# A change to a kernel

A Trainium2 kernel in Tile for eight cores. Each change is traced through the code before it is run; then its result is given, and at the end why.

## The inputs

From the reference program:

~~~python
kernel_name = 'mk_xattn_ffn_d1_seqx_r4_4c352e'
~~~

The reference program's inputs, by name, type and shape, before any split over the cores:

~~~text
x: bfloat16 [4, 512, 512]
ctx_1024: bfloat16 [4, 512, 256]
L0_xattn_Wq: bfloat16 [128, 256]
L0_xattn_bq: bfloat16 [128]
L0_xattn_Wk: bfloat16 [128, 256]
L0_xattn_bk: bfloat16 [128]
L0_ffn_W_up: bfloat16 [512, 512]
L0_ffn_W_down: bfloat16 [512, 512]
L0_ffn_W_gate: bfloat16 [8, 512]
L0_ffn_W_expert: bfloat16 [512, 512]
~~~

## The kernel

This version passes the check below.

~~~python
import concourse.bass as bass
import concourse.tile as tile
from concourse import mybir
from concourse.libnrt import (
    PhysicalAddress,
    get_dma_mask_from_physical,
    logical_to_physical_core_id,
)
BF = mybir.dt.bfloat16
F32 = mybir.dt.float32
ACTF = mybir.ActivationFunctionType
ALU = mybir.AluOpType
AX = mybir.AxisListType
ENG = mybir.EngineType
EPS = 1e-5
def input_shard_spec():
    return {
        "x": (("core_a", "core_b"), "hbm", None),
        "ctx_1024": (("core_a", "core_b"), None, None),
    }
def kernel(tc, ins, outs):
    nc = tc.nc
    ins = {k: v[tuple(slice(None) for _ in v.shape)] for k, v in ins.items()}
    x, ctx = ins["x"], ins["ctx_1024"]
    wq, wk = ins["L0_xattn_Wq"], ins["L0_xattn_Wk"]
    bq, bk = ins["L0_xattn_bq"], ins["L0_xattn_bk"]
    w_up, w_down = ins["L0_ffn_W_up"], ins["L0_ffn_W_down"]
    w_gate, w_exp = ins["L0_ffn_W_gate"], ins["L0_ffn_W_expert"]
    out = outs[0][:, :, :]
    with (
        tc.sbuf_pool(name="work", bufs=1) as wp,
        tc.psum_pool(name="ps_tp", bufs=1) as ptp,
        tc.psum_pool(name="ps_mm", bufs=3) as pmm,
    ):
        PIECES = [(0, 0, 256), (0, 256, 256), (1, 0, 256), (1, 256, 256)]
        recv = [wp.tile([128, 8, n], BF, name=f"recv{i}") for i, (_, _, n) in enumerate(PIECES)]
        osb = wp.tile([128, 2, 512], BF, name="osb")
        ctx_s = wp.tile([128, 4, 256], BF, name="ctx_s")
        ctx_v = ctx[0].rearrange("(t p) c -> p t c", p=128)
        wqk_s = wp.tile([128, 2, 256], BF, name="wqk_s")
        bqk_r = wp.tile([1, 2, 128], BF, name="bqk_r")
        x_s = wp.tile([128, 2, 512], BF, name="x_s")
        wup_s = wp.tile([128, 4, 512], BF, name="wup_s")
        wdn_s = wp.tile([128, 4, 512], BF, name="wdn_s")
        wex_s = wp.tile([128, 4, 512], BF, name="wex_s")
        wg_s = wp.tile([8, 512], BF, name="wg_s")
        ident = wp.tile([128, 128], BF, name="ident")
        warm = wp.tile([128, 512], BF, name="warm")
        nones = wp.tile([128, 128], BF, name="nones")
        one = wp.tile([1, 1], BF, name="one")
        epst = wp.tile([128, 1], F32, name="epst")
        with tc.collective(
            replica_groups=[list(range(8))], shared_outs=[r[:] for r in recv], sems=2 * len(PIECES)
        ) as cc:
          with tc.manual_schedule(engines={ENG.PE, ENG.DVE, ENG.Activation, ENG.Pool}):
            nc.sync.dma_start(out=ctx_s[:, 0:2, :], in_=ctx_v[:, 0:2, :])
            nc.sync.dma_start(out=ctx_s[:, 2:4, :], in_=ctx_v[:, 2:4, :])
            nc.sync.dma_start(out=wqk_s[:, 0, :], in_=wq)
            nc.sync.dma_start(out=wqk_s[:, 1, :], in_=wk)
            nc.sync.dma_start(out=x_s[:], in_=x[0].rearrange("(t p) d -> p t d", p=128))
            nc.sync.dma_start(out=bqk_r[:, 0, :], in_=bq.rearrange("(o p) -> o p", o=1))
            nc.sync.dma_start(out=bqk_r[:, 1, :], in_=bk.rearrange("(o p) -> o p", o=1))
            nc.sync.dma_start(out=wup_s[:], in_=w_up.rearrange("(t p) d -> p t d", p=128))
            nc.sync.dma_start(out=wdn_s[:], in_=w_down.rearrange("(t p) d -> p t d", p=128))
            nc.sync.dma_start(out=wex_s[:], in_=w_exp.rearrange("(t p) d -> p t d", p=128))
            nc.sync.dma_start(out=wg_s[:], in_=w_gate)
            nc.scalar.preload_act_table_set("natural_log_exp_and_others")
            nc.vector.memset(warm[:], 0.0)
            nc.vector.memset(nones[:], -1.0 / 512.0)
            nc.vector.memset(one[:], 1.0)
            nc.vector.memset(epst[:], EPS)
            nc.gpsimd.memset(ident[:], 0.0)
            nc.gpsimd.affine_select(
                out=ident[:], in_=ident[:], compare_op=ALU.not_equal,
                fill=1.0, base=0, pattern=[[-1, 128]], channel_multiplier=1,
            )
            idn = ident[:]
            def fill(n):
                wps = pmm.tile([128, 512], F32, name="wps", tag="mm")
                for i in range(n):
                    nc.tensor.matmul(wps[:], lhsT=warm[:, 0:128], rhs=warm[:], start=True, stop=True)
            fill(4)
            ctxT = wp.tile([128, 2, 512], BF, name="ctxT")
            ctxT_p = [ptp.tile([128, 512], BF, name="ctxT_p", tag="ab"[i]) for i in range(2)]
            wqkT_p = ptp.tile([128, 2, 2, 128], BF, name="wqkT_p", tag="c")
            wqkT = wp.tile([128, 2, 2, 128], BF, name="wqkT")
            for t in range(4):
                for cb in range(2):
                    nc.tensor.transpose(ctxT_p[cb][:, t * 128:(t + 1) * 128],
                                        ctx_s[:, t, cb * 128:(cb + 1) * 128], idn)
            for w in range(2):
                for cb in range(2):
                    nc.tensor.transpose(wqkT_p[:, w, cb, :], wqk_s[:, w, cb * 128:(cb + 1) * 128], idn)
            nc.vector.tensor_copy(ctxT[:, 0, :], ctxT_p[0][:])
            nc.scalar.copy(ctxT[:, 1, :], ctxT_p[1][:])
            nc.vector.tensor_copy(wqkT[:], wqkT_p[:])
            fill(1)
            b_p = ptp.tile([128, 2], F32, name="b_p", tag="sm")
            bqk = wp.tile([128, 2], F32, name="bqk")
            st6 = wp.tile([128, 2, 6], F32, name="st6")
            mv = wp.tile([128, 2, 2], F32, name="mv")
            ln1 = wp.tile([128, 2], F32, name="ln1")
            r1 = wp.tile([128, 2], F32, name="r1")
            xn = wp.tile([128, 2, 512], BF, name="xn")
            QT = wp.tile([128, 512], BF, name="QT")
            KT = wp.tile([128, 512], BF, name="KT")
            def proj(w, h, pool, tag):
                p = pool.tile([128, 256], F32, name="qk_p", tag=tag)
                for cb in range(2):
                    nc.tensor.matmul(p[:], lhsT=wqkT[:, w, cb, :], rhs=ctxT[:, cb, h * 256:(h + 1) * 256],
                                     start=cb == 0, stop=cb == 1)
                return p
            for w in range(2):
                nc.tensor.matmul(b_p[:, w:w + 1], lhsT=bqk_r[:, w, :], rhs=one[:],
                                 start=w == 0, stop=w == 1, skip_group_check=True)
            k0 = proj(1, 0, ptp, "d")
            k1 = proj(1, 1, pmm, "mm")
            q0 = proj(0, 0, pmm, "mm")
            q1 = proj(0, 1, pmm, "mm")
            nc.vector.bn_stats(st6[:, 0, :], x_s[:, 0, :])
            nc.vector.tensor_copy(bqk[:], b_p[:])
            nc.vector.tensor_scalar(KT[:, 0:256], k0[:], bqk[:, 1:2], None, op0=ALU.add)
            nc.scalar.activation(KT[:, 256:512], k1[:], ACTF.Identity, bias=bqk[:, 1:2])
            nc.vector.tensor_scalar(QT[:, 0:256], q0[:], bqk[:, 0:1], None, op0=ALU.add)
            nc.scalar.activation(QT[:, 256:512], q1[:], ACTF.Identity, bias=bqk[:, 0:1])
            nc.vector.bn_stats(st6[:, 1, :], x_s[:, 1, :])
            for t in range(2):
                nc.vector.bn_aggr(mv[:, t, :], st6[:, t, :])
            PT = wp.tile([128, 4, 4, 128], BF, name="PT")
            e_ps, pes, rss = {}, {}, {}
            def qk(q):
                e_ps[q] = pmm.tile([128, 512], F32, name="e_p", tag="mm")
                nc.tensor.matmul(e_ps[q][:], lhsT=QT[:, q * 128:(q + 1) * 128], rhs=KT[:], start=True, stop=True)
            def rowmax_exp(q):
                nmax = wp.tile([128, 1], F32, name="nmax", bufs=4)
                nc.vector.reduce_max(nmax[:], e_ps[q][:], axis=AX.X, negate=True)
                pes[q] = wp.tile([128, 512], BF, name="pe", bufs=4)
                rss[q] = wp.tile([128, 1], F32, name="ssum", bufs=4)
                nc.scalar.activation(pes[q][:], e_ps[q][:], ACTF.Exp, bias=nmax[:], accum_out=rss[q][:])
            def p_tr(q, p):
                for nb in range(4):
                    nc.tensor.transpose(p[:, nb, :], pes[q][:, nb * 128:(nb + 1) * 128], idn)
            xnT = wp.tile([128, 4, 256], BF, name="xnT")
            xsT = wp.tile([128, 4, 256], BF, name="xsT")
            def xT(src, name):
                p = ptp.tile([128, 4, 256], BF, name=name, tag="a")
                for kb in range(4):
                    for t in range(2):
                        nc.tensor.transpose(p[:, kb, t * 128:(t + 1) * 128], src[:, t, kb * 128:(kb + 1) * 128], idn)
                return p
            wupT = wp.tile([128, 4, 512], BF, name="wupT")
            wdnT = wp.tile([128, 4, 512], BF, name="wdnT")
            def wT(ws, h, tag):
                p = ptp.tile([128, 2, 512], BF, name="wT_p", tag=tag)
                for j in range(2):
                    for ot in range(4):
                        nc.tensor.transpose(p[:, j, ot * 128:(ot + 1) * 128],
                                            ws[:, ot, (h * 2 + j) * 128:(h * 2 + j + 1) * 128], idn)
                return p
            x1T = wp.tile([128, 4, 256], BF, name="x1T")
            x1c = wp.tile([128, 4, 256], BF, name="x1c")
            mub = wp.tile([128, 256], BF, name="mub")
            xps = {}
            def attn(q):
                xps[q] = pmm.tile([128, 256], F32, name="x1_ps", tag="mm")
                for nb in range(4):
                    nc.tensor.matmul(xps[q][:], lhsT=PT[:, q, nb, :], rhs=xnT[:, nb, :], start=nb == 0, stop=nb == 3)
            def resid(q):
                rs = wp.tile([128, 1], F32, name="rs", bufs=4)
                nc.vector.reciprocal(rs[:], rss[q][:])
                nc.vector.scalar_tensor_tensor(x1T[:, q, :], xps[q][:], rs[:], xsT[:, q, :],
                                               op0=ALU.mult, op1=ALU.add)
            def negmean(q):
                nc.tensor.matmul(mu_p[:], lhsT=nones[:], rhs=x1T[:, q, :], start=q == 0, stop=q == 3)
            xsT_p = xT(x_s, "xsT_p")
            nc.scalar.copy(xsT[:], xsT_p[:])
            qk(0)
            qk(1)
            nc.scalar.activation(ln1[:], mv[:, :, 1], ACTF.Ln, bias=epst[:])
            nc.scalar.activation(r1[:], ln1[:], ACTF.Exp, scale=-0.5)
            rowmax_exp(0)
            qk(2)
            wup0 = wT(wup_s, 0, "b")
            rowmax_exp(1)
            for t in range(2):
                nc.vector.tensor_scalar(xn[:, t, :], x_s[:, t, :], mv[:, t, 0:1], r1[:, t:t + 1],
                                        op0=ALU.subtract, op1=ALU.mult)
            pt0 = ptp.tile([128, 4, 128], BF, name="pt0", tag="c")
            p_tr(0, pt0)
            qk(3)
            xnT_p = xT(xn, "xnT_p")
            pt1 = ptp.tile([128, 4, 128], BF, name="pt1", tag="sm")
            p_tr(1, pt1)
            nc.scalar.copy(PT[:, 0, :, :], pt0[:])
            rowmax_exp(2)
            wup1 = wT(wup_s, 1, "d")
            rowmax_exp(3)
            nc.vector.tensor_copy(xnT[:], xnT_p[:])
            nc.vector.tensor_copy(PT[:, 1, :, :], pt1[:])
            pt2 = ptp.tile([128, 4, 128], BF, name="pt2", tag="c")
            p_tr(2, pt2)
            nc.scalar.copy(PT[:, 2, :, :], pt2[:])
            attn(0)
            pt3 = ptp.tile([128, 4, 128], BF, name="pt3", tag="sm")
            p_tr(3, pt3)
            nc.scalar.copy(PT[:, 3, :, :], pt3[:])
            resid(0)
            attn(1)
            nc.scalar.copy(wupT[:, 0:2, :], wup0[:])
            resid(1)
            attn(2)
            resid(2)
            attn(3)
            nc.scalar.copy(wupT[:, 2:4, :], wup1[:])
            wgT_p = ptp.tile([128, 4, 8], BF, name="wgT_p", tag="c")
            for kb in range(4):
                nc.tensor.transpose(wgT_p[:, kb, :], wg_s[:, kb * 128:(kb + 1) * 128], ident[0:8, 0:8])
            wgT = wp.tile([128, 4, 8], BF, name="wgT")
            nc.vector.tensor_copy(wgT[:], wgT_p[:])
            mu_p = ptp.tile([128, 256], F32, name="mu_p", tag="sm")
            x1_p = ptp.tile([128, 2, 512], BF, name="x1_p", tag="a")
            def x1_tr(q):
                for t in range(2):
                    nc.tensor.transpose(x1_p[:, t, q * 128:(q + 1) * 128], x1T[:, q, t * 128:(t + 1) * 128], idn)
            for q in range(2):
                negmean(q)
                x1_tr(q)
            wdn0 = wT(wdn_s, 0, "b")
            nc.scalar.copy(wdnT[:, 0:2, :], wdn0[:])
            negmean(2)
            x1_tr(2)
            resid(3)
            negmean(3)
            x1_tr(3)
            nc.vector.tensor_tensor(x1c[:, :, 0:128], x1T[:, :, 0:128],
                                    mu_p[:, 0:128].unsqueeze(1).to_broadcast([128, 4, 128]), op=ALU.add)
            wdn1 = wT(wdn_s, 1, "d")
            nc.scalar.copy(mub[:, 128:256], mu_p[:, 128:256])
            g = wp.tile([128, 2, 4, 128], BF, name="g")
            x1s = wp.tile([128, 2, 512], BF, name="x1s")
            t1 = wp.tile([128, 2, 512], F32, name="t1")
            s6 = wp.tile([128, 2, 6], F32, name="s6")
            m2 = wp.tile([128, 2, 2], F32, name="m2")
            l2 = wp.tile([128, 2], F32, name="l2")
            r2 = wp.tile([128, 2], F32, name="r2")
            top = wp.tile([128, 2, 8], F32, name="top")
            df = wp.tile([128, 2, 2], F32, name="df")
            pr = wp.tile([128, 2, 2], F32, name="pr")
            prs = wp.tile([128, 2], F32, name="prs")
            pri = wp.tile([128, 2], F32, name="pri")
            rw = wp.tile([128, 2, 2], F32, name="rw")
            rws = wp.tile([128, 2], F32, name="rws")
            sc = wp.tile([128, 2], F32, name="sc")
            def ln2(t):
                nc.vector.bn_stats(s6[:, t, :], x1_p[:, t, :])
                nc.vector.bn_aggr(m2[:, t, :], s6[:, t, :])
                nc.scalar.activation(l2[:, t:t + 1], m2[:, t, 1:2], ACTF.Ln, bias=epst[:])
                nc.scalar.activation(r2[:, t:t + 1], l2[:, t:t + 1], ACTF.Exp, scale=-0.5)
            def gate_logits(t):
                lg_p = ptp.tile([128, 8], F32, name="lg_p", tag="c")
                for kb in range(4):
                    nc.tensor.matmul(lg_p[:], lhsT=x1c[:, kb, t * 128:(t + 1) * 128], rhs=wgT[:, kb, :],
                                     start=kb == 0, stop=kb == 3)
                nc.vector.max(top[:, t, :], lg_p[:])
                nc.vector.tensor_scalar(df[:, t, :], top[:, t, 0:2], top[:, t, 0:1], None, op0=ALU.subtract)
                nc.scalar.activation(pr[:, t, :], df[:, t, :], ACTF.Exp, scale=r2[:, t:t + 1],
                                     accum_out=prs[:, t:t + 1])
            def gate_weights(t):
                nc.vector.reciprocal(pri[:, t:t + 1], prs[:, t:t + 1])
                nc.vector.tensor_scalar(rw[:, t, :], pr[:, t, :], pri[:, t:t + 1], 0.0, op0=ALU.mult, op1=ALU.add,
                                        accum_out=rws[:, t:t + 1])
                nc.vector.tensor_tensor(sc[:, t:t + 1], rws[:, t:t + 1], r2[:, t:t + 1], op=ALU.mult)
            def up(t):
                lt = slice(t * 128, (t + 1) * 128)
                z_p = pmm.tile([128, 4, 128], F32, name="z_p", tag="mm")
                for ob in range(4):
                    for kb in range(4):
                        nc.tensor.matmul(z_p[:, ob, :], lhsT=wupT[:, kb, ob * 128:(ob + 1) * 128],
                                         rhs=x1c[:, kb, lt], start=kb == 0, stop=kb == 3)
                nc.scalar.activation(g[:, t, :, :], z_p[:], ACTF.Relu)
            ex_ps, dn_ps = {}, {}
            def expert(i):
                t, c0, n = PIECES[i]
                ex_ps[i] = pmm.tile([128, n], F32, name="ex_p", tag="mm")
                for kb in range(4):
                    nc.tensor.matmul(ex_ps[i][:], lhsT=x1c[:, kb, t * 128:(t + 1) * 128], rhs=wex_s[:, kb, c0:c0 + n],
                                     start=kb == 0, stop=kb == 3)
            def down(i):
                t, c0, n = PIECES[i]
                dn_ps[i] = ptp.tile([128, n], F32, name="dn_p", tag=("sm", "d")[i % 2])
                for kb in range(4):
                    nc.tensor.matmul(dn_ps[i][:], lhsT=g[:, t, kb, :], rhs=wdnT[:, kb, c0:c0 + n],
                                     start=kb == 0, stop=kb == 3)
            def add_expert(i):
                t, c0, n = PIECES[i]
                nc.vector.scalar_tensor_tensor(t1[:, t, c0:c0 + n], ex_ps[i][:], sc[:, t:t + 1], x1s[:, t, c0:c0 + n],
                                               op0=ALU.mult, op1=ALU.add)
            def add_shared(i):
                t, c0, n = PIECES[i]
                nc.vector.scalar_tensor_tensor(osb[:, t, c0:c0 + n], dn_ps[i][:], r2[:, t:t + 1], t1[:, t, c0:c0 + n],
                                               op0=ALU.mult, op1=ALU.add)
            ln2(0)
            gate_logits(0)
            nc.scalar.copy(x1s[:, 0, :], x1_p[:, 0, :])
            nc.vector.tensor_tensor(x1c[:, :, 128:256], x1T[:, :, 128:256],
                                    mub[:, 128:256].unsqueeze(1).to_broadcast([128, 4, 128]), op=ALU.add)
            nc.vector.tensor_copy(wdnT[:, 2:4, :], wdn1[:])
            up(0)
            gate_weights(0)
            expert(0)
            ln2(1)
            down(0)
            add_expert(0)
            expert(1)
            add_shared(0)
            gate_logits(1)
            down(1)
            add_expert(1)
            gate_weights(1)
            add_shared(1)
            nc.scalar.copy(x1s[:, 1, :], x1_p[:, 1, :])
            up(1)
            expert(2)
            down(2)
            add_expert(2)
            add_shared(2)
            expert(3)
            add_expert(3)
            down(3)
            add_shared(3)
          out_v = out.rearrange("b s d -> (b s) d").rearrange("(r t p) d -> p r t d", r=8, t=2)
          def mask_of(rank, arm):
              chip0 = arm.logical - arm.logical % 8
              src = logical_to_physical_core_id(chip0 + rank, arm.node_id_4)
              dst = logical_to_physical_core_id(chip0, arm.node_id_4)
              return get_dma_mask_from_physical(src, dst), PhysicalAddress.from_phys(dst, node_id=arm.node_id_4)
          def lanes(rank, arm):
              return bin(mask_of(rank, arm)[0]).count("1")
          for arm in tc.SwitchCoreId([ENG.Pool, ENG.SP, ENG.Activation], n=256):
              rank = arm.logical % 8
              if rank == 0:
                  cc.wait_entry_barrier(synchronizes=[r[:] for r in recv])
                  groups = [[r for r in range(1, 8) if (lanes(r, arm) == 16) == near] for near in (True, False)]
                  for i, (t, c0, n) in enumerate(PIECES):
                      nc.sync.dma_start(out=out_v[:, 0, t, c0:c0 + n], in_=osb[:, t, c0:c0 + n])
                      for k, group in enumerate(groups):
                          if not group:
                              continue
                          queue = (nc.sync, nc.scalar)[k]
                          cc.wait_inc(cc.sems[2 * i + k], sum(lanes(r, arm) for r in group),
                                      acquire=[recv[i][:, r, :] for r in group])
                          runs = []
                          for r in group:
                              if runs and runs[-1][1] == r:
                                  runs[-1][1] = r + 1
                              else:
                                  runs.append([r, r + 1])
                          for a, b in runs:
                              queue.dma_start(out=out_v[:, a:b, t, c0:c0 + n], in_=recv[i][:, a:b, :])
              else:
                  mask, pa = mask_of(rank, arm)
                  k = 0 if lanes(rank, arm) == 16 else 1
                  for i, (t, c0, n) in enumerate(PIECES):
                      cc.remote_dma(recv[i][:, rank, :], osb[:, t, c0:c0 + n], remote_sem=cc.sems[2 * i + k],
                                    pid=pa.pnc, routing_id=pa.rid, dma_engine_mask=mask)
~~~

## The check

Each version is built for the chip and then run in the instruction-level simulator with its race detector on. The run must end, and the outputs must be finite and agree with the reference within bounds. A version can fail by a data race, a semaphore race, a deadlock, NaN or inf, wrong values, a read of memory that it has not written, or a refusal by the build. The simulator fills memory that was never written with NaN and refuses most reads of bytes that still belong to an earlier tile. Tile gives a tile its slot at its first write; tiles of one tag take their slots in the order in which the code first writes them, while other ready work may be reordered; a deadlock over slots is found when the kernel is built. The race detector takes semaphore waits and drains, with what follows from them, as order. Queue order serves between TensorE's matmuls and transposes, except in the row-tile case below; on another engine it does not order a compute instruction's write after an earlier compute instruction's read, whatever the distance. It also counts as data races, when nothing orders them, two engines on one PSUM bank and 32-partition quadrant, reads included; two matmuls from different row tiles of one tiling mode into one bank and quadrant; and two Pool instructions in which different Q7 cores both read or both write the same 16 partitions, the cores being counted from each operand's start partition. A wait on an engine's compute instruction covers its earlier compute instructions. Most reads of SBUF or PSUM bytes last written under another tensor's name are refused, padding included.

## Change 1, to the kernel above

~~~diff
--- before.py
+++ after.py
@@ -60,10 +60,10 @@
             nc.sync.dma_start(out=x_s[:], in_=x[0].rearrange("(t p) d -> p t d", p=128))
             nc.sync.dma_start(out=bqk_r[:, 0, :], in_=bq.rearrange("(o p) -> o p", o=1))
             nc.sync.dma_start(out=bqk_r[:, 1, :], in_=bk.rearrange("(o p) -> o p", o=1))
+            nc.sync.dma_start(out=wg_s[:], in_=w_gate)
             nc.sync.dma_start(out=wup_s[:], in_=w_up.rearrange("(t p) d -> p t d", p=128))
             nc.sync.dma_start(out=wdn_s[:], in_=w_down.rearrange("(t p) d -> p t d", p=128))
             nc.sync.dma_start(out=wex_s[:], in_=w_exp.rearrange("(t p) d -> p t d", p=128))
-            nc.sync.dma_start(out=wg_s[:], in_=w_gate)
             nc.scalar.preload_act_table_set("natural_log_exp_and_others")
             nc.vector.memset(warm[:], 0.0)
             nc.vector.memset(nones[:], -1.0 / 512.0)
@@ -82,20 +82,22 @@
             fill(4)
             ctxT = wp.tile([128, 2, 512], BF, name="ctxT")
             ctxT_p = [ptp.tile([128, 512], BF, name="ctxT_p", tag="ab"[i]) for i in range(2)]
-            wqkT_p = ptp.tile([128, 2, 2, 128], BF, name="wqkT_p", tag="c")
+            wkT_p = ptp.tile([128, 2, 128], BF, name="wkT_p", tag="c")
+            wqT_p = ptp.tile([128, 2, 128], BF, name="wqT_p", tag="sm")
             wqkT = wp.tile([128, 2, 2, 128], BF, name="wqkT")
             for t in range(4):
                 for cb in range(2):
                     nc.tensor.transpose(ctxT_p[cb][:, t * 128:(t + 1) * 128],
                                         ctx_s[:, t, cb * 128:(cb + 1) * 128], idn)
-            for w in range(2):
+            for w, p in ((1, wkT_p), (0, wqT_p)):
                 for cb in range(2):
-                    nc.tensor.transpose(wqkT_p[:, w, cb, :], wqk_s[:, w, cb * 128:(cb + 1) * 128], idn)
+                    nc.tensor.transpose(p[:, cb, :], wqk_s[:, w, cb * 128:(cb + 1) * 128], idn)
             nc.vector.tensor_copy(ctxT[:, 0, :], ctxT_p[0][:])
             nc.scalar.copy(ctxT[:, 1, :], ctxT_p[1][:])
-            nc.vector.tensor_copy(wqkT[:], wqkT_p[:])
+            nc.vector.tensor_copy(wqkT[:, 1], wkT_p[:])
+            nc.scalar.copy(wqkT[:, 0], wqT_p[:])
             fill(1)
-            b_p = ptp.tile([128, 2], F32, name="b_p", tag="sm")
+            b_p = ptp.tile([128, 2], F32, name="b_p", tag="d")
             bqk = wp.tile([128, 2], F32, name="bqk")
             st6 = wp.tile([128, 2, 6], F32, name="st6")
             mv = wp.tile([128, 2, 2], F32, name="mv")
@@ -110,20 +112,20 @@
                     nc.tensor.matmul(p[:], lhsT=wqkT[:, w, cb, :], rhs=ctxT[:, cb, h * 256:(h + 1) * 256],
                                      start=cb == 0, stop=cb == 1)
                 return p
+            k0 = proj(1, 0, pmm, "mm")
             for w in range(2):
                 nc.tensor.matmul(b_p[:, w:w + 1], lhsT=bqk_r[:, w, :], rhs=one[:],
                                  start=w == 0, stop=w == 1, skip_group_check=True)
-            k0 = proj(1, 0, ptp, "d")
+            q0 = proj(0, 0, pmm, "mm")
             k1 = proj(1, 1, pmm, "mm")
-            q0 = proj(0, 0, pmm, "mm")
-            q1 = proj(0, 1, pmm, "mm")
+            q1 = proj(0, 1, ptp, "c")
             nc.vector.bn_stats(st6[:, 0, :], x_s[:, 0, :])
             nc.vector.tensor_copy(bqk[:], b_p[:])
-            nc.vector.tensor_scalar(KT[:, 0:256], k0[:], bqk[:, 1:2], None, op0=ALU.add)
+            nc.scalar.activation(KT[:, 0:256], k0[:], ACTF.Identity, bias=bqk[:, 1:2])
             nc.scalar.activation(KT[:, 256:512], k1[:], ACTF.Identity, bias=bqk[:, 1:2])
+            nc.vector.bn_stats(st6[:, 1, :], x_s[:, 1, :])
             nc.vector.tensor_scalar(QT[:, 0:256], q0[:], bqk[:, 0:1], None, op0=ALU.add)
             nc.scalar.activation(QT[:, 256:512], q1[:], ACTF.Identity, bias=bqk[:, 0:1])
-            nc.vector.bn_stats(st6[:, 1, :], x_s[:, 1, :])
             for t in range(2):
                 nc.vector.bn_aggr(mv[:, t, :], st6[:, t, :])
             PT = wp.tile([128, 4, 4, 128], BF, name="PT")
@@ -140,7 +142,7 @@
             def p_tr(q, p):
                 for nb in range(4):
                     nc.tensor.transpose(p[:, nb, :], pes[q][:, nb * 128:(nb + 1) * 128], idn)
-            xnT = wp.tile([128, 4, 256], BF, name="xnT")
+            xnT = wp.tile([128, 2, 4, 128], BF, name="xnT")
             xsT = wp.tile([128, 4, 256], BF, name="xsT")
             def xT(src, name):
                 p = ptp.tile([128, 4, 256], BF, name=name, tag="a")
@@ -161,81 +163,97 @@
             x1c = wp.tile([128, 4, 256], BF, name="x1c")
             mub = wp.tile([128, 256], BF, name="mub")
             xps = {}
-            def attn(q):
-                xps[q] = pmm.tile([128, 256], F32, name="x1_ps", tag="mm")
+            xb_p = []
+            def attn(q, t):
+                if t == 0:
+                    xps[q] = pmm.tile([128, 128], F32, name="x1_ps", tag="mm")
+                    o = xps[q][:]
+                else:
+                    if q == 0:
+                        xb_p.append(ptp.tile([128, 4, 128], F32, name="xb_p", tag="c"))
+                    o = xb_p[0][:, q, :]
                 for nb in range(4):
-                    nc.tensor.matmul(xps[q][:], lhsT=PT[:, q, nb, :], rhs=xnT[:, nb, :], start=nb == 0, stop=nb == 3)
-            def resid(q):
-                rs = wp.tile([128, 1], F32, name="rs", bufs=4)
-                nc.vector.reciprocal(rs[:], rss[q][:])
-                nc.vector.scalar_tensor_tensor(x1T[:, q, :], xps[q][:], rs[:], xsT[:, q, :],
+                    nc.tensor.matmul(o, lhsT=PT[:, q, nb, :], rhs=xnT[:, t, nb, :], start=nb == 0, stop=nb == 3)
+            rs = wp.tile([128, 4], F32, name="rs")
+            def resid(q, t):
+                src = xps[q][:] if t == 0 else xb_p[0][:, q, :]
+                lt = slice(t * 128, (t + 1) * 128)
+                if t == 0:
+                    nc.vector.reciprocal(rs[:, q:q + 1], rss[q][:])
+                nc.vector.scalar_tensor_tensor(x1T[:, q, lt], src, rs[:, q:q + 1], xsT[:, q, lt],
                                                op0=ALU.mult, op1=ALU.add)
-            def negmean(q):
-                nc.tensor.matmul(mu_p[:], lhsT=nones[:], rhs=x1T[:, q, :], start=q == 0, stop=q == 3)
+            def negmean(t, q):
+                lt = slice(t * 128, (t + 1) * 128)
+                nc.tensor.matmul(mu_p[:, lt], lhsT=nones[:], rhs=x1T[:, q, lt], start=q == 0, stop=q == 3)
             xsT_p = xT(x_s, "xsT_p")
-            nc.scalar.copy(xsT[:], xsT_p[:])
             qk(0)
             qk(1)
             nc.scalar.activation(ln1[:], mv[:, :, 1], ACTF.Ln, bias=epst[:])
             nc.scalar.activation(r1[:], ln1[:], ACTF.Exp, scale=-0.5)
+            nc.scalar.copy(xsT[:], xsT_p[:])
+            nc.gpsimd.tensor_scalar(xn[:, 1, :], x_s[:, 1, :], mv[:, 1, 0:1], r1[:, 1:2],
+                                    op0=ALU.subtract, op1=ALU.mult)
             rowmax_exp(0)
             qk(2)
+            wgT_p = ptp.tile([128, 4, 8], BF, name="wgT_p", tag="sm")
+            for kb in range(4):
+                nc.tensor.transpose(wgT_p[:, kb, :], wg_s[:, kb * 128:(kb + 1) * 128], ident[0:8, 0:8])
+            wgT = wp.tile([128, 4, 8], BF, name="wgT")
             wup0 = wT(wup_s, 0, "b")
             rowmax_exp(1)
-            for t in range(2):
-                nc.vector.tensor_scalar(xn[:, t, :], x_s[:, t, :], mv[:, t, 0:1], r1[:, t:t + 1],
-                                        op0=ALU.subtract, op1=ALU.mult)
+            nc.vector.tensor_scalar(xn[:, 0, :], x_s[:, 0, :], mv[:, 0, 0:1], r1[:, 0:1],
+                                    op0=ALU.subtract, op1=ALU.mult)
+            nc.vector.tensor_copy(wgT[:], wgT_p[:])
+            rowmax_exp(2)
+            qk(3)
             pt0 = ptp.tile([128, 4, 128], BF, name="pt0", tag="c")
             p_tr(0, pt0)
-            qk(3)
-            xnT_p = xT(xn, "xnT_p")
+            rowmax_exp(3)
+            xnT_p = ptp.tile([128, 2, 4, 128], BF, name="xnT_p", tag="a")
+            def xn_tr(t):
+                for nb in range(4):
+                    nc.tensor.transpose(xnT_p[:, t, nb, :], xn[:, t, nb * 128:(nb + 1) * 128], idn)
+            xn_tr(0)
             pt1 = ptp.tile([128, 4, 128], BF, name="pt1", tag="sm")
             p_tr(1, pt1)
-            nc.scalar.copy(PT[:, 0, :, :], pt0[:])
-            rowmax_exp(2)
+            xn_tr(1)
+            nc.vector.tensor_copy(PT[:, 0, :, :], pt0[:])
+            nc.vector.tensor_copy(PT[:, 1, :, :], pt1[:])
             wup1 = wT(wup_s, 1, "d")
-            rowmax_exp(3)
-            nc.vector.tensor_copy(xnT[:], xnT_p[:])
-            nc.vector.tensor_copy(PT[:, 1, :, :], pt1[:])
             pt2 = ptp.tile([128, 4, 128], BF, name="pt2", tag="c")
             p_tr(2, pt2)
             nc.scalar.copy(PT[:, 2, :, :], pt2[:])
-            attn(0)
+            for t in range(2):
+                nc.vector.tensor_copy(xnT[:, t], xnT_p[:, t])
             pt3 = ptp.tile([128, 4, 128], BF, name="pt3", tag="sm")
             p_tr(3, pt3)
             nc.scalar.copy(PT[:, 3, :, :], pt3[:])
-            resid(0)
-            attn(1)
+            attn(0, 0)
+            resid(0, 0)
+            attn(1, 0)
+            resid(1, 0)
             nc.scalar.copy(wupT[:, 0:2, :], wup0[:])
-            resid(1)
-            attn(2)
-            resid(2)
-            attn(3)
+            attn(2, 0)
+            resid(2, 0)
+            attn(3, 0)
+            resid(3, 0)
             nc.scalar.copy(wupT[:, 2:4, :], wup1[:])
-            wgT_p = ptp.tile([128, 4, 8], BF, name="wgT_p", tag="c")
-            for kb in range(4):
-                nc.tensor.transpose(wgT_p[:, kb, :], wg_s[:, kb * 128:(kb + 1) * 128], ident[0:8, 0:8])
-            wgT = wp.tile([128, 4, 8], BF, name="wgT")
-            nc.vector.tensor_copy(wgT[:], wgT_p[:])
+            attn(0, 1)
+            attn(1, 1)
             mu_p = ptp.tile([128, 256], F32, name="mu_p", tag="sm")
             x1_p = ptp.tile([128, 2, 512], BF, name="x1_p", tag="a")
-            def x1_tr(q):
-                for t in range(2):
-                    nc.tensor.transpose(x1_p[:, t, q * 128:(q + 1) * 128], x1T[:, q, t * 128:(t + 1) * 128], idn)
-            for q in range(2):
-                negmean(q)
-                x1_tr(q)
+            def x1_tr(t, q):
+                nc.tensor.transpose(x1_p[:, t, q * 128:(q + 1) * 128], x1T[:, q, t * 128:(t + 1) * 128], idn)
+            for q in range(4):
+                negmean(0, q)
+            for q in range(4):
+                x1_tr(0, q)
+            nc.vector.tensor_tensor(x1c[:, :, 0:128], x1T[:, :, 0:128],
+                                    mu_p[:, 0:128].unsqueeze(1).to_broadcast([128, 4, 128]), op=ALU.add)
+            attn(2, 1)
+            attn(3, 1)
             wdn0 = wT(wdn_s, 0, "b")
             nc.scalar.copy(wdnT[:, 0:2, :], wdn0[:])
-            negmean(2)
-            x1_tr(2)
-            resid(3)
-            negmean(3)
-            x1_tr(3)
-            nc.vector.tensor_tensor(x1c[:, :, 0:128], x1T[:, :, 0:128],
-                                    mu_p[:, 0:128].unsqueeze(1).to_broadcast([128, 4, 128]), op=ALU.add)
-            wdn1 = wT(wdn_s, 1, "d")
-            nc.scalar.copy(mub[:, 128:256], mu_p[:, 128:256])
             g = wp.tile([128, 2, 4, 128], BF, name="g")
             x1s = wp.tile([128, 2, 512], BF, name="x1s")
             t1 = wp.tile([128, 2, 512], F32, name="t1")
@@ -257,12 +275,13 @@
                 nc.scalar.activation(l2[:, t:t + 1], m2[:, t, 1:2], ACTF.Ln, bias=epst[:])
                 nc.scalar.activation(r2[:, t:t + 1], l2[:, t:t + 1], ACTF.Exp, scale=-0.5)
             def gate_logits(t):
-                lg_p = ptp.tile([128, 8], F32, name="lg_p", tag="c")
+                lg_p = ptp.tile([128, 8], F32, name="lg_p", tag=("sm", "c")[t])
                 for kb in range(4):
                     nc.tensor.matmul(lg_p[:], lhsT=x1c[:, kb, t * 128:(t + 1) * 128], rhs=wgT[:, kb, :],
                                      start=kb == 0, stop=kb == 3)
                 nc.vector.max(top[:, t, :], lg_p[:])
                 nc.vector.tensor_scalar(df[:, t, :], top[:, t, 0:2], top[:, t, 0:1], None, op0=ALU.subtract)
+            def gate_exp(t):
                 nc.scalar.activation(pr[:, t, :], df[:, t, :], ACTF.Exp, scale=r2[:, t:t + 1],
                                      accum_out=prs[:, t:t + 1])
             def gate_weights(t):
@@ -273,10 +292,11 @@
             def up(t):
                 lt = slice(t * 128, (t + 1) * 128)
                 z_p = pmm.tile([128, 4, 128], F32, name="z_p", tag="mm")
-                for ob in range(4):
-                    for kb in range(4):
+                for kb in range(4):
+                    for ob in range(4):
                         nc.tensor.matmul(z_p[:, ob, :], lhsT=wupT[:, kb, ob * 128:(ob + 1) * 128],
-                                         rhs=x1c[:, kb, lt], start=kb == 0, stop=kb == 3)
+                                         rhs=x1c[:, kb, lt], start=kb == 0 and ob == 0, stop=kb == 3,
+                                         skip_group_check=True)
                 nc.scalar.activation(g[:, t, :, :], z_p[:], ACTF.Relu)
             ex_ps, dn_ps = {}, {}
             def expert(i):
@@ -287,7 +307,7 @@
                                      start=kb == 0, stop=kb == 3)
             def down(i):
                 t, c0, n = PIECES[i]
-                dn_ps[i] = ptp.tile([128, n], F32, name="dn_p", tag=("sm", "d")[i % 2])
+                dn_ps[i] = ptp.tile([128, n], F32, name="dn_p", tag=("b", "d")[i % 2])
                 for kb in range(4):
                     nc.tensor.matmul(dn_ps[i][:], lhsT=g[:, t, kb, :], rhs=wdnT[:, kb, c0:c0 + n],
                                      start=kb == 0, stop=kb == 3)
@@ -300,26 +320,38 @@
                 nc.vector.scalar_tensor_tensor(osb[:, t, c0:c0 + n], dn_ps[i][:], r2[:, t:t + 1], t1[:, t, c0:c0 + n],
                                                op0=ALU.mult, op1=ALU.add)
             ln2(0)
+            for q in range(2):
+                resid(q, 1)
+            up(0)
+            wdn1 = wT(wdn_s, 1, "d")
             gate_logits(0)
+            gate_exp(0)
             nc.scalar.copy(x1s[:, 0, :], x1_p[:, 0, :])
+            nc.vector.tensor_copy(wdnT[:, 2:4, :], wdn1[:])
+            gate_weights(0)
+            expert(0)
+            for q in range(2, 4):
+                resid(q, 1)
+            down(0)
+            add_expert(0)
+            add_shared(0)
+            for q in range(4):
+                negmean(1, q)
+            nc.scalar.copy(mub[:, 128:256], mu_p[:, 128:256])
+            expert(1)
+            for q in range(4):
+                x1_tr(1, q)
             nc.vector.tensor_tensor(x1c[:, :, 128:256], x1T[:, :, 128:256],
                                     mub[:, 128:256].unsqueeze(1).to_broadcast([128, 4, 128]), op=ALU.add)
-            nc.vector.tensor_copy(wdnT[:, 2:4, :], wdn1[:])
-            up(0)
-            gate_weights(0)
-            expert(0)
-            ln2(1)
-            down(0)
-            add_expert(0)
-            expert(1)
-            add_shared(0)
-            gate_logits(1)
             down(1)
             add_expert(1)
-            gate_weights(1)
             add_shared(1)
+            ln2(1)
             nc.scalar.copy(x1s[:, 1, :], x1_p[:, 1, :])
             up(1)
+            gate_logits(1)
+            gate_exp(1)
+            gate_weights(1)
             expert(2)
             down(2)
             add_expert(2)
@@ -342,7 +374,8 @@
                   cc.wait_entry_barrier(synchronizes=[r[:] for r in recv])
                   groups = [[r for r in range(1, 8) if (lanes(r, arm) == 16) == near] for near in (True, False)]
                   for i, (t, c0, n) in enumerate(PIECES):
-                      nc.sync.dma_start(out=out_v[:, 0, t, c0:c0 + n], in_=osb[:, t, c0:c0 + n])
+                      if c0 + n == 512:
+                          nc.sync.dma_start(out=out_v[:, 0, t, :], in_=osb[:, t, :])
                       for k, group in enumerate(groups):
                           if not group:
                               continue
~~~

### Trace

1. The diff in order, without judgement.
   - The `wg_s` load moves ahead of `wup_s` on the SP queue.
   - `wqkT_p` splits into `wkT_p` (tag c) and `wqT_p` (tag sm), and `b_p` moves from sm to d.
   - `k0` goes to mm and `q1` to tag c. The `KT` bias add for `k0` moves to ScalarE, and `bn_stats` moves up.
   - `xnT` becomes `[128, 2, 4, 128]`. `attn`, `resid`, `negmean` and `x1_tr` are split by half t, with the new tile `xb_p` on tag c.
   - `xn[:, 1, :]` is computed on Pool. `wgT_p` goes to sm, earlier. `pt0` is copied by VectorE.
   - `lg_p` takes tag `("sm", "c")[t]`. `gate_exp` is split off. `up` swaps its loops and changes its start flags.
   - `dn_p` uses tags b and d. The tail is reordered, and rank 0 stores `osb` once per t.

2. Space: `ptp` has tags a, b, c, sm and d with `bufs=1`, and `pmm` has three slots, so 5 + 3 = 8 banks. `xb_p` is 4 × 128 × 4 = 2048 bytes, exactly one bank. Nothing overflows.

3. Is the projection block sound? `wkT_p` is filled for w = 1 and copied to `wqkT[:, 1]`; `wqT_p` is filled for w = 0 and copied to `wqkT[:, 0]`. `proj(w, ...)` reads `wqkT[:, w, cb, :]`, so the indices match. `q1` takes tag c after the copy of `wkT_p`, which is written earlier. `b_p` is the first tile of tag d. This holds.

4. Is the Pool instruction legal? `nc.gpsimd.tensor_scalar(xn[:, 1, :], x_s[:, 1, :], mv[:, 1, 0:1], r1[:, 1:2], ...)` has only SBUF operands, and the Trainium skill's PSUM page bars GpSimd only from PSUM. `mv` and `r1` are written earlier by VectorE and ScalarE, under those names, and Tile adds the waits. `xn_tr(1)` reads the result later.

5. Does `xnT` keep its meaning? `xn_tr(t)` puts the transpose of block nb of half t into `xnT_p[:, t, nb, :]`, and `attn(q, t)` takes `xnT[:, t, nb, :]`, the same 128 columns that the old layout held at `[nb, t*128:(t+1)*128]`. It agrees.

6. Do accumulation groups in one bank clear each other? In `xb_p`, `attn(0, 1)` finishes four matmuls before `attn(1, 1)` starts. The later start clears bits but not data, as the Trainium skill's PSUM page states, and no further add goes to the closed group. `mu_p` columns 0:128 close before `negmean(1, 0)` begins. In `up`, only kb = 0, ob = 0 carries start; ob = 1, 2 and 3 at kb = 0 find clear bits and overwrite, and kb = 1 to 3 add. The sums are right.

7. Slot order, tag mm (three slots): wps, wps, k0, q0, k1, e0, e1, e2, e3, xps0 to xps3, z0, ex0, ex1, z1, ex2, ex3. For e3 the slot of e0 must be free, and `rowmax_exp(0)` is written before `qk(3)`. For xps1 the slot is e2's, read by `rowmax_exp(2)` earlier. For z0 it is xps1's, read by `resid(1, 0)`. Each of these trips is closed by an earlier reader.

8. Tags a, b and d. On a: ctxT_p[0], xsT_p, xnT_p, x1_p; `nc.scalar.copy(xsT[:], xsT_p[:])` precedes `xn_tr(0)`, and both `xnT_p` copies precede `x1_tr(0, 0)`. On b: ctxT_p[1], wup0, wdn0, dn 0, dn 2; each is copied or consumed before the next first write. On d: b_p, wup1, wdn1, dn 1, dn 3; the same holds.

9. Tag c: wkT_p, q1, pt0, pt2, xb_p, then `lg_p` for t = 1. The last readers of `xb_p` are `resid(2, 1)` and `resid(3, 1)`, written after `expert(0)`, and `gate_logits(1)` comes after `up(1)`. So `xb_p` is finished first.

10. Tag sm: wqT_p, wgT_p, pt1, pt3, mu_p, then `lg_p` for t = 0. wgT_p is copied before `p_tr(1, pt1)`; pt1 before pt3; pt3 before `negmean(0, 0)`. What of the handover from mu_p to lg_p? `mu_p` is created once and first written by `negmean(0, 0)`. `gate_logits(0)` allocates with `tag=("sm", "c")[t]`, which is sm for t = 0, and it stands right after `wdn1 = wT(wdn_s, 1, "d")`.

11. Is `mu_p` finished there? No. Further down, after `add_shared(0)`, come `for q in range(4): negmean(1, q)`, which writes `mu_p[:, 128:256]`, and `nc.scalar.copy(mub[:, 128:256], mu_p[:, 128:256])`. A slot is released after every accessor of its tile, so the one sm slot comes free only after those five instructions.

12. Can they run before the first `lg_p` matmul? All are in the block `tc.manual_schedule(engines={ENG.PE, ENG.DVE, ENG.Activation, ENG.Pool})`, where TensorE keeps the written order. TensorE's order is `up(0)`, the `wdn1` transposes, the `lg_p` matmuls, `expert(0)`, `down(0)`, `negmean(1, 0..3)`. The matmul into `lg_p` waits for the release of `mu_p`, and that release waits for `negmean(1, q)` behind it on the same queue. A second cycle runs through VectorE: `resid(2, 1)`, which `negmean(1, 2)` needs, is written behind `nc.vector.max(top[:, 0, :], lg_p[:])`. The old code had `lg_p` on c after `wgT_p`, so this overlap is new.

13. The remaining places, briefly. The `osb` store at c0 + n = 512 happens for pieces 1 and 3, covers `osb[:, t, :]` whole, and has shapes `[128, 512]` on both sides. `rs[:, q:q + 1]` is written in `resid(q, 0)` before `resid(q, 1)` reads it. `gate_exp(0)` follows `ln2(0)`, which writes `r2`. Nothing fails there.

14. Weighing: the single fault is the sm slot, held by `mu_p` across `gate_logits(0)`. It is certain if the manual order is kept, and it is met while the kernel is built, ahead of any race or value. Only a scheduler free to move TensorE, VectorE and ScalarE work could avoid it, and the block names all three engines. The forecast is a deadlock over slots found by the build.

Verdict before the run: it deadlocks (chance of passing: 4 in 100).

### Result

The version deadlocked.

~~~text
concourse.bass_interp.DeadlockException: Deadlock detected!
Tile lg_p_434 (needed by I-435, InstMatmult from kernel.py::280) is waiting for a slot of tag 'sm' of pool 'ps_tp' (bufs=1); all of that tag's slots are held by mu_p_357.
If the tiles on a line above must be live at the same time, raise bufs= for their tag or give some of them another tag.
Core 0, ins I-436, InstMatmult from kernel.py::280 deadlocked waiting for instruction I-435, InstMatmult from kernel.py::280 to start in instruction I-436
Core 0, ins I-437, InstMatmult from kernel.py::280 deadlocked waiting for instruction I-436, InstMatmult from kernel.py::280 to start in instruction I-437
Core 0, ins I-439, InstMax from kernel.py::282 deadlocked waiting for instruction I-438, InstMatmult from kernel.py::280 to complete in instruction I-439
Core 0, ins I-440, InstTensorScalarPtr from kernel.py::283 deadlocked waiting for instruction I-439, InstMax from kernel.py::282 to complete in instruction I-440
Core 0, ins I-441, InstActivation from kernel.py::285 deadlocked waiting for instruction I-440, InstTensorScalarPtr from kernel.py::283 to complete in instruction I-441
Core 0, ins I-442, InstTensorCopy from kernel.py::329 deadlocked waiting for instruction I-441, InstActivation from kernel.py::285 to start in instruction I-442
Core 0, ins I-443, InstTensorCopy from kernel.py::330 deadlocked waiting for instruction I-440, InstTensorScalarPtr from kernel.py::283 to start in instruction I-443
Core 0, ins I-444, InstReciprocal from kernel.py::288 deadlocked waiting for instruction I-441, InstActivation from kernel.py::285 to complete in instruction I-444
Core 0, ins I-444, InstReciprocal from kernel.py::288 deadlocked waiting for instruction I-443, InstTensorCop
~~~

## Trying a fix

Steps 10 to 12 found it: I-435, the first matmul into lg_p_434, waits for tag sm of ps_tp, held by mu_p_357. The repair needs a bank free before negmean(1, q): b is idle between the wdn0 copy and down(0).

~~~diff
--- before.py
+++ after.py
@@ -276,5 +276,5 @@
                 nc.scalar.activation(r2[:, t:t + 1], l2[:, t:t + 1], ACTF.Exp, scale=-0.5)
             def gate_logits(t):
-                lg_p = ptp.tile([128, 8], F32, name="lg_p", tag=("sm", "c")[t])
+                lg_p = ptp.tile([128, 8], F32, name="lg_p", tag=("b", "c")[t])
                 for kb in range(4):
                     nc.tensor.matmul(lg_p[:], lhsT=x1c[:, kb, t * 128:(t + 1) * 128], rhs=wgT[:, kb, :],
~~~

Tag b now runs ctxT_p[1], wup0, wdn0, lg_p, dn 0, dn 2. The copy of wdn0 is written before gate_logits(0), and its maximum before down(0), so both handovers close. mu_p then keeps sm to the end; the total stays eight banks. The second lg_p still follows xb_p on c. The remaining risk is a fault that the deadlock hid, such as the Pool instruction or the start flags in up; both read as sound. Chance of passing: 90 in 100.

The patched version passed the check.

The pass confirms that the change builds and agrees with the reference once the first logits leave sm; the patched version was not run on a chip. The patch cures the fault and keeps the rest of the change. It adds two slot waits: the first `lg_p` matmul now waits for the copy of `wdn0`, and the first matmul of `down(0)` waits for the maximum that reads `lg_p`. The second `lg_p` can stay on c, whose last `xb_p` readers precede it.

## Why change 1 failed

The deciding rule is the check's slot rule: a tile takes its slot at its first write, and with `bufs=1` that write waits until every accessor of the holder is done. `manual_schedule` fixes the order on TensorE, so accessors written behind the waiting matmul cannot overtake it. Before the change the first `lg_p` was on c, behind `wgT_p`, whose only reader was already written, and `mu_p` kept sm until its last read.

On a chip. The build stops while the instructions are being ordered, so no program exists and nothing reaches a chip.

The trace in hindsight. Steps 10 to 12 decided it, and the message confirms them.

Step 11 holds: "the one sm slot comes free only after those five instructions". Four matmuls and one copy are indeed five; the first half's accessors count too, but they come earlier.

Step 8's order on b gains one tile in the patched version, between wdn0 and dn 0. The deadlock settles step 14's doubt about a scheduler free to reorder, and the pass shows that the check finds no second fault behind it.

To carry over. When a tile is moved to another tag, or accesses are reordered, inside a manually ordered block, list every access of the tile whose slot the new tile will take. Check that none stands behind the new tile's first write in its engine's order or waits for that write, directly or through another engine.
